# A change to a kernel

A Trainium2 kernel in raw Bass. Each change is traced through the code before it is run; then its result is given, and at the end why.

## The inputs

From the reference program:

~~~python
kernel_name = 'mk_cond_seq_d1_seqx_r4_af4df1'
~~~

The reference program's inputs, by name, type and shape:

~~~text
x: float32 [16, 256, 256]
cond_1024: float32 [16, 256]
L0_cond_ln_g: float32 [256]
L0_cond_ln_b: float32 [256]
L0_cond_Wg: float32 [256, 256]
L0_cond_bg: float32 [256]
L0_cond_Wb: float32 [256, 256]
L0_cond_bb: float32 [256]
L0_cond_Wqkv: float32 [768, 256]
L0_cond_bqkv: float32 [768]
L0_cond_Wp: float32 [256, 256]
L0_cond_bp: float32 [256]
L0_cond_W1: float32 [1024, 256]
L0_cond_b1: float32 [1024]
L0_cond_W2: float32 [256, 1024]
L0_cond_b2: float32 [256]
~~~

## The kernel

This version passes the check below.

~~~python
from contextlib import ExitStack
import concourse.bass as bass
from concourse import mybir
F32 = mybir.dt.float32
F32R = mybir.dt.float32r
F16 = mybir.dt.float16
BF16 = mybir.dt.bfloat16
ALU = mybir.AluOpType
ACT = mybir.ActivationFunctionType
AX = mybir.AxisListType
P = 128
B, N, D, H = 16, 256, 256, 16
HD = D // H
KT = D // P
TT = N // P
HH = H // 2
EPS = 1e-5
ROWS = 4 * HD + 2
VC = 2 * HD
LAG = 3
LEAD = 1
PR = 8
S_MT1, S_Q, S_K, S_MT0, S_AT, S_V, S_P, S_XT = 1, 2, 3, 7, 8, 8, 10, 13
WARM = 14
NSTK = 9
S_O1, S_O0 = 3, 11
def cond_block(nc, x, condT, vectors, WgT, WbT, WqkvT, WpT, bp, out):
    gb_dram = nc.dram_tensor("gb_rows", (B, 2 * D), F32, kind="Internal").ap()
    with ExitStack() as ctx:
        def sb(name, shape, dt=F32):
            return ctx.enter_context(nc.sbuf_tensor(name, shape, dt))
        def pb(name):
            return ctx.enter_context(nc.psum_tensor(name, [P, 512], F32))
        def sem(name):
            return ctx.enter_context(nc.semaphore(name))
        wqkv = sb("wqkv", [P, KT, 3 * D])
        wqkv_h = sb("wqkv_h", [P, KT, 3 * D], F32R)
        wqkv_l = sb("wqkv_l", [P, KT, 3 * D], F32R)
        wp = sb("wp", [P, KT, D])
        wp_h = sb("wp_h", [P, KT, D], F32R)
        wp_l = sb("wp_l", [P, KT, D], F32R)
        wg = sb("wg", [P, KT, D])
        wb = sb("wb", [P, KT, D])
        cond = sb("cond", [P, KT, B])
        vrows = sb("vrows", [7 * KT, P])
        vecs = sb("vecs", [P, 7, KT])
        row = sb("row", [1, 3 * D])
        row_l = sb("row_l", [1, 3 * D], F32R)
        rows = sb("rows", [P, 3 * D], F32R)
        ones_r = sb("ones_r", [P, N], F32R)
        ones = sb("ones", [P, P])
        ident = sb("ident", [P, P])
        zrows = sb("zrows", [2 * HH, N])
        zeros = sb("zeros", [P, 512], BF16)
        bv16 = sb("bv16", [P, KT])
        gT = sb("gT", [P, KT, B])
        bT = sb("bT", [P, KT, B])
        gfull = sb("gfull", [P, KT, B])
        bfull = sb("bfull", [P, KT, B])
        gbrow = sb("gbrow", [B, 2 * D])
        xa = sb("xa", [P, 2, TT, D])
        stats = sb("stats", [P, TT, 6])
        mv = sb("mv", [P, TT, 2])
        pause = sb("pause", [P, 1])
        vare = sb("vare", [P, 2, TT])
        rstd = sb("rstd", [P, 2, TT])
        minus_half = sb("minus_half", [P, 2, TT])
        xn = sb("xn", [P, TT, D])
        gcol = sb("gcol", [P, KT])
        bcol = sb("bcol", [P, KT])
        hT = sb("hT", [P, KT, N])
        hT_h = sb("hT_h", [P, 2, KT, N], F32R)
        hT_l = sb("hT_l", [P, 2, KT, N], F32R)
        qk_h = sb("qk_h", [P, 2, 2, 2, N], F32R)
        qk_l = sb("qk_l", [P, 2, 2, 2, N], F32R)
        qst = sb("qst", [P, 2, H, N], F32R)
        kst = sb("kst", [P, 2, H, N], F32R)
        v_st = sb("v_st", [P, 2, TT, H, VC])
        mx = sb("mx", [P, 2, 2, P])
        m_h = sb("m_h", [HH * TT, 2, P], F32R)
        m_l = sb("m_l", [HH * TT, 2, P], F32R)
        p32 = sb("p32", [P, PR, KT * N])
        oT = sb("oT", [P, 2, 2 * N])
        rec = sb("rec", [P, 2, TT, HH, 1])
        att = sb("att", [P, TT, D])
        aT_h = sb("aT_h", [P, KT, N], F32R)
        aT_l = sb("aT_l", [P, KT, N], F32R)
        xd = sb("xd", [P, 2, TT, D])
        gb = sb("gb", [P, 2, 2 * D])
        h1 = sb("h1", [P, TT, D])
        stats2 = sb("stats2", [P, TT, 6])
        mv2 = sb("mv2", [P, TT, 2])
        h1b = sb("h1b", [P, TT, D])
        y = sb("y", [P, 2, TT, D])
        st_ps = [pb("st0"), pb("st1")]
        sa_ps = [pb("sa0"), pb("sa1")]
        pv_ps = [pb("pv0"), pb("pv1")]
        m0, m1 = pb("m0"), pb("m1")
        small_in = sem("small_in")
        wqkv_in = sem("wqkv_in")
        wp_in = sem("wp_in")
        x_in = [sem("x_in0"), sem("x_in1")]
        xd_in = [sem("xd_in0"), sem("xd_in1")]
        stack_in = [[sem(f"stack_in{g}{p}") for p in range(2)] for g in range(2)]
        max_in = [[sem(f"max_in{g}{p}") for p in range(2)] for g in range(2)]
        ones_in = sem("ones_in")
        qk_row_in = sem("qk_row_in")
        out_row_in = sem("out_row_in")
        y_out = [sem("y_out0"), sem("y_out1")]
        gb_out = sem("gb_out")
        ident_zero = sem("ident_zero")
        ident_ready = sem("ident_ready")
        zeros_ready = sem("zeros_ready")
        pad_k_zero = sem("pad_k_zero")
        pad_1_zero = sem("pad_1_zero")
        rows_zero = sem("rows_zero")
        mx_zero = sem("mx_zero")
        pad_v_zero = sem("pad_v_zero")
        wqkvh_ready = sem("wqkvh_ready")
        wph_ready = sem("wph_ready")
        wqkvl_ready = sem("wqkvl_ready")
        wpl_ready = sem("wpl_ready")
        vecT_done = sem("vecT_done")
        vecs_ready = sem("vecs_ready")
        bv16_ready = sem("bv16_ready")
        gammaT_done = sem("gammaT_done")
        gT_ready = sem("gT_ready")
        gfull_ready = sem("gfull_ready")
        gbrow_done = sem("gbrow_done")
        gbrow_ready = sem("gbrow_ready")
        brow_done = sem("brow_done")
        brow_ready = sem("brow_ready")
        rowh_ready = sem("rowh_ready")
        rowl_ready = sem("rowl_ready")
        consts_ready = sem("consts_ready")
        v_step = sem("v_step")
        rstd_ready = sem("rstd_ready")
        xn_ready = sem("xn_ready")
        xnT_done = sem("xnT_done")
        hT_ready = sem("hT_ready")
        hTh_ready = sem("hTh_ready")
        hTl_ready = sem("hTl_ready")
        gcol_ready = sem("gcol_ready")
        q_done = sem("q_done")
        k_done = sem("k_done")
        qh_ready = sem("qh_ready")
        kh_ready = sem("kh_ready")
        ql_ready = sem("ql_ready")
        kl_ready = sem("kl_ready")
        v_done = sem("v_done")
        v_ready = sem("v_ready")
        sa_done = sem("sa_done")
        max_done = sem("max_done")
        mT_done = sem("mT_done")
        mh_ready = sem("mh_ready")
        ml_ready = sem("ml_ready")
        st_done = sem("st_done")
        exp_done = sem("exp_done")
        pv_done = sem("pv_done")
        oT_ready = sem("oT_ready")
        o_done = sem("o_done")
        rec_ready = sem("rec_ready")
        att_ready = sem("att_ready")
        attT_done = sem("attT_done")
        aTh_ready = sem("aTh_ready")
        aTl_ready = sem("aTl_ready")
        proj_done = sem("proj_done")
        h1_ready = sem("h1_ready")
        ln2_step = sem("ln2_step")
        h1b_ready = sem("h1b_ready")
        y_ready = sem("y_ready")
        def wait(eng, s, value):
            if value > 0:
                eng.wait_ge(s, value)
        def raw(ap):
            return ap.bitcast(F32)
        def has(a):
            return 0 <= a < B
        def first(a):
            return a == 0
        def half(a):
            return a // 2
        def par(a):
            return a % 2
        def steps(body, first=-2, last=B + 1):
            for b in range(first, last):
                body(b)
        x_t = x.rearrange("b (p t) d -> b p t d", p=P)
        out_t = out.rearrange("b (p t) d -> b p t d", p=P)
        block = ctx.enter_context(nc.Block())
        @block.sync
        def _(sp):
            sp.dma_start(xa[:, 0], x_t[0]).then_inc(x_in[0], 16)
            for dst, src in [
                (vrows[:], vectors),
                (cond[:], condT.rearrange("(k p) n -> p k n", p=P)),
                (wg[:], WgT.rearrange("(k p) n -> p k n", p=P)),
                (wb[:], WbT.rearrange("(k p) n -> p k n", p=P)),
                (row[:, 0:2 * D], vectors[4 * KT:6 * KT, :].rearrange("(a r) n -> a (r n)", a=1)),
                (row[:, 2 * D:3 * D], bp.rearrange("(a n) -> a n", a=1)),
            ]:
                sp.dma_start(dst, src).then_inc(small_in, 16)
            sp.dma_start(wqkv[:], WqkvT.rearrange("(k p) n -> p k n", p=P)).then_inc(wqkv_in, 16)
            sp.dma_start(xa[:, 1], x_t[1]).then_inc(x_in[1], 16)
            sp.dma_start(wp[:], WpT.rearrange("(k p) n -> p k n", p=P)).then_inc(wp_in, 16)
            sp.wait_ge(rowl_ready, 1)
            sp.dma_start(raw(rows[1:2, 0:2 * D]), raw(row_l[:, 0:2 * D])).then_inc(qk_row_in, 16)
            sp.wait_ge(consts_ready, 4)
            sp.wait_ge(pad_k_zero, 1)
            sp.wait_ge(pad_1_zero, 2)
            sp.dma_start(raw(kst[4 * HD:ROWS]).rearrange("r p h n -> r (p h n)"), ones[:]).then_inc(ones_in, 16)
            sp.wait_ge(gbrow_ready, 1)
            sp.dma_start(gb_dram, gbrow[:]).then_inc(gb_out, 16)
            sp.wait_ge(rowl_ready, 2)
            sp.dma_start(raw(rows[1:2, 2 * D:3 * D]), raw(row_l[:, 2 * D:3 * D])).then_inc(out_row_in, 16)
            sp.wait_ge(gb_out, 16)
            def stack(a, g, t):
                if not has(a):
                    return
                if first(a):
                    sp.wait_ge(pad_v_zero, 1)
                wait(sp, st_done, 16 * (a - 2) + HH * (g + 1))
                wait(sp, (ql_ready, kl_ready)[t], 1 * a + 1)
                s, p = stack_in[g][par(a)], par(a)
                dst, hi, lo = (qst, kst)[t], qk_h[:, p, t, g, :], qk_l[:, p, t, g, :]
                for r, src in enumerate((hi, lo, hi, lo) if t == 0 else (hi, hi, lo, lo)):
                    sp.dma_start(raw(dst[r * HD:(r + 1) * HD, p, g * HH:(g + 1) * HH, :]),
                                 raw(src)).then_inc(s, 16)
                if t == 0:
                    sp.dma_start(raw(qst[4 * HD:ROWS, p, g * HH:(g + 1) * HH, :]), zrows[:]).then_inc(s, 16)
            def maxima(a, g):
                if not has(a):
                    return
                wait(sp, ml_ready, 2 * a + g + 1)
                p = par(a)
                for r, m in ((0, m_h), (1, m_l)):
                    sp.dma_start(raw(qst[4 * HD + r:4 * HD + r + 1, p, g * HH:(g + 1) * HH, :])
                                 .rearrange("a h (t n) -> a (h t) n", t=TT),
                                 raw(m[:, g, :])).then_inc(max_in[g][p], 16)
            def step(b):
                stack(b + 1, 1, 0)
                stack(b + 1, 1, 1)
                maxima(b, 1)
                if has(b + 4):
                    wait(sp, xn_ready, 1 * (b + 2) + 1)
                    sp.dma_start(xa[:, par(b + 4)], x_t[b + 4]).then_inc(x_in[par(b + 4)], 16)
                stack(b + 2, 0, 0)
                maxima(b + 1, 0)
                stack(b + 2, 0, 1)
                if has(b):
                    wait(sp, y_ready, 1 * (b - 2) + 1)
                    sp.dma_start(xd[:, par(b)], x_t[b]).then_inc(xd_in[par(b)], 16)
                    sp.dma_start(gb[:, par(b)], gb_dram[b].rearrange("(a n) -> a n", a=1)
                                 .broadcast_to([P, 2 * D])).then_inc(xd_in[par(b)], 16)
                if has(b - 2):
                    wait(sp, y_ready, 1 * (b - 2) + 1)
                    sp.dma_start(out_t[b - 2], y[:, par(b - 2)]).then_inc(y_out[par(b - 2)], 16)
            steps(step, last=B + 2)
            for p in range(2):
                sp.wait_ge(y_out[p], 16 * (B // 2))
        @block.gpsimd
        def _(pool):
            pool.memset(ident[:], 0.0).then_inc(ident_zero, 1)
            pool.wait_ge(ident_zero, 1)
            pool.affine_select(out=ident[:], in_=ident[:], compare_op=ALU.not_equal, fill=1.0, base=0,
                               pattern=[[-1, P]], channel_multiplier=1).then_inc(ident_ready, 1)
            def step(b):
                for h in range(H):
                    if h == 4:
                        one, two = has(b + 3), has(b - 2)
                        if one:
                            wait(pool, v_step, 3 * (b + 3) + 3)
                            wait(pool, xn_ready, 1 * (b + 3))
                        if two:
                            wait(pool, ln2_step, 4 * (b - 2) + 3)
                            wait(pool, y_ready, 1 * (b - 2))
                        which = slice(0 if one else 1, 2 if two else 1)
                        pool.tensor_tensor(rstd[:, which], vare[:, which], minus_half[:, which],
                                           ALU.pow).then_inc(rstd_ready, 1)
                    if h == 1 and has(b - 2):
                        wait(pool, h1_ready, 1 * (b - 2) + 1)
                        wait(pool, y_ready, 1 * (b - 3) + 1)
                        pool.tensor_tensor(h1b[:], h1[:],
                                           gb[:, par(b - 2), D:2 * D].rearrange("p (a n) -> p a n", a=1)
                                           .broadcast_to([P, TT, D]), ALU.add).then_inc(h1b_ready, 1)
            pool.memset(raw(kst[:, 0]), 0.0).then_inc(pad_k_zero, 1)
            pool.memset(raw(rows[:]), 0.0).then_inc(rows_zero, 1)
            pool.memset(mx[:].rearrange("p a g c -> p (a g c)"), 0.0).then_inc(mx_zero, 1)
            step(-3)
            steps(step, last=B + 2)
        @block.scalar
        def _(act):
            def high_h(a, k):
                if not has(a):
                    return
                wait(act, xnT_done, 1 * a + 1)
                wait(act, v_done, 1 * (a - 2) + 1)
                nc.scalar.activation(hT_h[:, par(a), k, :], m0[:, k * N:(k + 1) * N], ACT.Identity,
                                     bias=bcol[:, k:k + 1], scale=gcol[:, k:k + 1]).then_inc(hTh_ready, 1)
            def high_max(a, g, ps):
                wait(act, mT_done, 2 * a + g + 1)
                wait(act, max_in[g][1 - par(a)], 32 * half(a - 1) + 32)
                nc.scalar.activation(m_h[:, g, :], ps[0:HH * TT, 0:P], ACT.Copy, scale=-1.0).then_inc(mh_ready, 1)
            def evict_out(a, g):
                if not has(a):
                    return
                wait(act, pv_done, 4 * a + 2 * g + 2)
                wait(act, o_done, 2 * (a - 1) + g + 1)
                nc.scalar.activation(oT[:, g, :], pv_ps[g][:], ACT.Copy).then_inc(oT_ready, 1)
            def step(b):
                for h in range(H):
                    if h == S_O1:
                        evict_out(b - 1, 1)
                    if h == S_O0:
                        evict_out(b, 0)
                    if h == S_Q + 4 and has(b + 2):
                        a = b + 2
                        wait(act, q_done, 1 * a + 1)
                        wait(act, stack_in[1][par(a)], 16 * NSTK * half(a))
                        wait(act, stack_in[0][par(a)], 16 * NSTK * half(a))
                        nc.scalar.activation(qk_h[:, par(a), 0].rearrange("p g n -> p (g n)"), m0[:],
                                             ACT.Copy).then_inc(qh_ready, 1)
                    if h == S_K + 4 and has(b + 2):
                        a = b + 2
                        wait(act, k_done, 1 * a + 1)
                        nc.scalar.activation(qk_h[:, par(a), 1].rearrange("p g n -> p (g n)"), m1[:],
                                             ACT.Copy).then_inc(kh_ready, 1)
                    if h == S_AT + 1 and has(b - 1):
                        wait(act, attT_done, 1 * (b - 1) + 1)
                        wait(act, proj_done, 1 * (b - 2) + 1)
                        nc.scalar.activation(aT_h[:].rearrange("p k n -> p (k n)"), m1[:],
                                             ACT.Copy).then_inc(aTh_ready, 1)
                    if h == S_V + 4 and has(b + 1):
                        a = b + 1
                        wait(act, v_done, 1 * a + 1)
                        wait(act, pv_done, 4 * (a - 1))
                        nc.scalar.activation(v_st[:, par(a), :, :, 0:HD],
                                             m0[:].rearrange("p (t h d) -> p t h d", t=TT, h=H),
                                             ACT.Copy).then_inc(v_ready, 1)
                    if h == S_MT1 + 1 and has(b):
                        high_max(b, 1, m1)
                    if h == S_MT0 + 1 and has(b + 1):
                        high_max(b + 1, 0, m0)
                    if h == S_XT + 1 and has(b + 3):
                        a = b + 3
                        wait(act, xnT_done, 1 * a + 1)
                        wait(act, gcol_ready, 1 * a + 1)
                        wait(act, hTl_ready, 1 * a)
                        for k in range(KT):
                            o = nc.scalar.activation(hT[:, k, :], m0[:, k * N:(k + 1) * N], ACT.Identity,
                                                     bias=bcol[:, k:k + 1], scale=gcol[:, k:k + 1])
                        o.then_inc(hT_ready, 1)
                    if h == 15:
                        high_h(b + 3, 0)
                        high_h(b + 3, 1)
                    if has(b):
                        i = 16 * b + h
                        wait(act, st_done, i + 1)
                        if h % 4 == 0:
                            wait(act, pv_done, 4 * b + h // 4 + 1 - PR // 4)
                        nc.scalar.activation(p32[:, h % PR, :], st_ps[h % 2][:], ACT.Exp).then_inc(exp_done, 1)
            act.wait_ge(consts_ready, 1)
            for pad in (kst, qst):
                nc.scalar.activation(pad[:, 1].rearrange("p h n -> p (h n)"),
                                     ones[:, 0:1].broadcast_to([P, H * N]), ACT.Copy, scale=0.0).then_inc(pad_1_zero, 1)
            act.wait_ge(wqkv_in, 16)
            nc.scalar.activation(wqkv_h[:], wqkv[:], ACT.Copy).then_inc(wqkvh_ready, 1)
            step(-3)
            act.wait_ge(wp_in, 16)
            nc.scalar.activation(wp_h[:], wp[:], ACT.Copy).then_inc(wph_ready, 1)
            steps(step)
        @block.vector
        def _(dve):
            def maximum(a, h):
                if not has(a):
                    return
                wait(dve, sa_done, 16 * a + h + 1)
                wait(dve, mT_done, 2 * (a - 2) + h // HH + 1)
                if first(a) and h == 0:
                    dve.wait_ge(mx_zero, 1)
                dve.tensor_reduce(mx[:, par(a), h // HH, (h % HH) * TT:(h % HH + 1) * TT],
                                  sa_ps[h % 2][:].rearrange("p (t n) -> p t n", t=TT),
                                  AX.X, ALU.max).then_inc(max_done, 1)
            def low_max(a, g):
                if not has(a):
                    return
                wait(dve, mh_ready, 2 * a + g + 1)
                dve.scalar_tensor_tensor(out=m_l[:, g, :], in0=(m0 if g == 0 else m1)[0:HH * TT, 0:P], scalar=-1.0,
                                         in1=m_h[:, g, :], op0=ALU.mult, op1=ALU.subtract).then_inc(ml_ready, 1)
            def normalise(a, g, stage):
                if not has(a):
                    return
                sums = pv_ps[g][:].rearrange("p (t h d) -> p t h d", t=TT, h=HH)
                if stage == 0:
                    wait(dve, o_done, 2 * a + g + 1)
                    dve.reciprocal(rec[:, g], sums[:, :, :, HD:HD + 1]).then_inc(rec_ready, 1)
                if stage == 1:
                    wait(dve, rec_ready, 2 * a + g + 1)
                    wait(dve, attT_done, 1 * (a - 1) + 1)
                    dve.tensor_tensor(att[:, :, g * P:(g + 1) * P].rearrange("p t (h d) -> p t h d", h=HH),
                                      sums[:, :, :, 0:HD], rec[:, g].broadcast_to([P, TT, HH, HD]),
                                      ALU.mult).then_inc(att_ready, 1)
            def low_qk(a, t, ps, hi_ready, lo_ready):
                if not has(a):
                    return
                wait(dve, hi_ready, 1 * a + 1)
                if t == 0:
                    wait(dve, stack_in[1][par(a)], 16 * NSTK * half(a))
                    wait(dve, stack_in[0][par(a)], 16 * NSTK * half(a))
                dve.tensor_tensor(qk_l[:, par(a), t].rearrange("p g n -> p (g n)"), ps[:],
                                  qk_h[:, par(a), t].rearrange("p g n -> p (g n)"),
                                  ALU.subtract).then_inc(lo_ready, 1)
            def norm1(a, stage):
                if not has(a):
                    return
                if stage == 0:
                    wait(dve, x_in[par(a)], 16 * (half(a) + 1))
                    for t in range(TT):
                        o = dve.bn_stats(stats[:, t, :], xa[:, par(a), t, :])
                    o.then_inc(v_step, 1)
                if stage == 1:
                    wait(dve, v_step, 3 * a + 1)
                    dve.memset(pause[:], 0.0)
                    for t in range(TT):
                        o = dve.bn_aggr(mv[:, t, :], stats[:, t, :])
                    o.then_inc(v_step, 1)
                if stage == 2:
                    wait(dve, v_step, 3 * a + 2)
                    dve.tensor_scalar(vare[:, 0], mv[:, :, 1], EPS, None, ALU.add).then_inc(v_step, 1)
                if stage == 3:
                    wait(dve, rstd_ready, 1 * a + 1)
                    wait(dve, xnT_done, 1 * a)
                    for t in range(TT):
                        o = dve.tensor_scalar(xn[:, t, :], xa[:, par(a), t, :], mv[:, t, 0:1], rstd[:, 0, t:t + 1],
                                              ALU.subtract, ALU.mult)
                    o.then_inc(xn_ready, 1)
                if stage == 4:
                    wait(dve, hTh_ready, 2 * a)
                    dve.tensor_copy(gcol[:], gfull[:, :, a])
                    dve.tensor_copy(bcol[:], bfull[:, :, a]).then_inc(gcol_ready, 1)
            def low_h(a, in_set_up=False):
                if not has(a) or first(a) != in_set_up:
                    return
                wait(dve, hTh_ready, 2 * a + 2)
                dve.tensor_tensor(hT_l[:, par(a)], hT[:], hT_h[:, par(a)], ALU.subtract).then_inc(hTl_ready, 1)
            def low_att(a):
                if not has(a):
                    return
                wait(dve, aTh_ready, 1 * a + 1)
                dve.tensor_tensor(aT_l[:].rearrange("p k n -> p (k n)"), m1[:],
                                  aT_h[:].rearrange("p k n -> p (k n)"), ALU.subtract).then_inc(aTl_ready, 1)
            def residual(a, stage):
                if not has(a):
                    return
                if stage == 0:
                    wait(dve, proj_done, 1 * a + 1)
                    wait(dve, xd_in[par(a)], 32 * (half(a) + 1))
                    wait(dve, h1b_ready, 1 * a)
                    dve.tensor_tensor(h1[:].rearrange("p t n -> p (t n)"), m1[:],
                                      xd[:, par(a)].rearrange("p t n -> p (t n)"), ALU.add).then_inc(h1_ready, 1)
                if stage == 1:
                    wait(dve, h1_ready, 1 * a + 1)
                    for t in range(TT):
                        o = dve.bn_stats(stats2[:, t, :], h1[:, t, :])
                    o.then_inc(ln2_step, 1)
                if stage == 2:
                    wait(dve, ln2_step, 4 * a + 1)
                    dve.memset(pause[:], 0.0)
                    for t in range(TT):
                        o = dve.bn_aggr(mv2[:, t, :], stats2[:, t, :])
                    o.then_inc(ln2_step, 1)
                if stage == 3:
                    wait(dve, ln2_step, 4 * a + 2)
                    dve.tensor_scalar(vare[:, 1], mv2[:, :, 1], EPS, None, ALU.add).then_inc(ln2_step, 1)
                if stage == 4:
                    wait(dve, y_out[par(a)], 16 * half(a))
                    for t in range(TT):
                        o = dve.scalar_tensor_tensor(out=y[:, par(a), t, :], in0=h1[:, t, :], scalar=mv2[:, t, 0:1],
                                                     in1=gb[:, par(a), 0:D], op0=ALU.subtract, op1=ALU.mult)
                    o.then_inc(ln2_step, 1)
                if stage == 5:
                    wait(dve, ln2_step, 4 * a + 4)
                    wait(dve, rstd_ready, 1 * a + 6)
                    wait(dve, h1b_ready, 1 * a + 1)
                    for t in range(TT):
                        o = dve.scalar_tensor_tensor(out=y[:, par(a), t, :], in0=y[:, par(a), t, :],
                                                     scalar=rstd[:, 1, t:t + 1], in1=h1b[:, t, :],
                                                     op0=ALU.mult, op1=ALU.add)
                    o.then_inc(y_ready, 1)
            def step(b):
                between = {
                    (0, 0): [lambda: residual(b - 2, 2)],
                    (0, 1): [lambda: low_h(b + 2), lambda: residual(b - 2, 3)],
                    (2, 0): [lambda: norm1(b + 3, 0), lambda: low_max(b, 1)],
                    (2, 1): [lambda: norm1(b + 3, 1)],
                    (4, 0): [lambda: residual(b - 2, 4), lambda: norm1(b + 3, 2)],
                    (5, 0): [lambda: normalise(b - 1, 1, 0)],
                    (5, 1): [lambda: normalise(b - 1, 1, 1)],
                    (6, 1): [lambda: low_qk(b + 2, 0, m0, qh_ready, ql_ready)],
                    (7, 1): [lambda: low_qk(b + 2, 1, m1, kh_ready, kl_ready)],
                    (8, 1): [lambda: low_max(b + 1, 0), lambda: residual(b - 2, 5)],
                    (9, 1): [lambda: low_att(b - 1)],
                    (11, 0): [lambda: norm1(b + 3, 3)],
                    (11, 1): [lambda: norm1(b + 3, 4)],
                    (13, 0): [lambda: normalise(b, 0, 0)],
                    (13, 1): [lambda: normalise(b, 0, 1)],
                    (14, 1): [lambda: residual(b - 1, 0)],
                    (15, 0): [lambda: residual(b - 1, 1)],
                }
                for h in range(H):
                    for part in between.get((h, 0), []):
                        part()
                    i = h + LEAD
                    maximum(b + 1 + i // H, i % H)
                    for part in between.get((h, 1), []):
                        part()
            dve.memset(ones[:], 1.0).then_inc(consts_ready, 1)
            dve.memset(minus_half[:], -0.5).then_inc(consts_ready, 1)
            dve.memset(raw(ones_r[:]), 1.0).then_inc(consts_ready, 1)
            dve.memset(zrows[:], 0.0).then_inc(consts_ready, 1)
            dve.memset(v_st[:, :, :, :, HD:VC].rearrange("p a t h d -> p (a t h) d"), D ** 0.5).then_inc(consts_ready, 1)
            dve.memset(raw(qst[:, 0]), 0.0).then_inc(pad_v_zero, 1)
            dve.memset(zeros[:], 0.0).then_inc(zeros_ready, 1)
            for stage in range(3):
                norm1(0, stage)
            dve.wait_ge(small_in, 16 * 6)
            dve.wait_ge(rows_zero, 1)
            dve.tensor_copy(rows[0:1, 0:2 * D], row[:, 0:2 * D]).then_inc(rowh_ready, 1)
            norm1(0, 3)
            dve.wait_ge(rowh_ready, 1)
            dve.tensor_tensor(row_l[:, 0:2 * D], row[:, 0:2 * D], rows[0:1, 0:2 * D],
                              ALU.subtract).then_inc(rowl_ready, 1)
            dve.wait_ge(vecT_done, 1)
            dve.tensor_copy(vecs[:].rearrange("p v k -> p (v k)"), pv_ps[0][:, 0:7 * KT]).then_inc(vecs_ready, 1)
            dve.wait_ge(vecs_ready, 1)
            dve.tensor_scalar(bv16[:], vecs[:, 6, :], D ** -0.5, None, ALU.mult).then_inc(bv16_ready, 1)
            dve.wait_ge(gammaT_done, 1)
            for k in range(KT):
                dve.tensor_scalar(gT[:, k, :], pv_ps[1][:, 16 * k:16 * k + B], vecs[:, 2, k:k + 1], None, ALU.add)
                o = dve.tensor_scalar(bT[:, k, :], pv_ps[1][:, 32 + 16 * k:32 + 16 * k + B], vecs[:, 3, k:k + 1],
                                      None, ALU.add)
            o.then_inc(gT_ready, 1)
            dve.wait_ge(gT_ready, 1)
            for k in range(KT):
                dve.tensor_scalar(gfull[:, k, :], gT[:, k, :], vecs[:, 0, k:k + 1], None, ALU.mult)
                o = dve.scalar_tensor_tensor(out=bfull[:, k, :], in0=gT[:, k, :], scalar=vecs[:, 1, k:k + 1],
                                             in1=bT[:, k, :], op0=ALU.mult, op1=ALU.add)
            o.then_inc(gfull_ready, 1)
            dve.wait_ge(gfull_ready, 1)
            norm1(0, 4)
            dve.wait_ge(wqkvh_ready, 1)
            dve.tensor_tensor(wqkv_l[:], wqkv[:], wqkv_h[:], ALU.subtract).then_inc(wqkvl_ready, 1)
            low_h(0, in_set_up=True)
            dve.wait_ge(gbrow_done, 1)
            dve.tensor_copy(gbrow[:], st_ps[0][0:B, :]).then_inc(gbrow_ready, 1)
            dve.wait_ge(wph_ready, 1)
            dve.tensor_tensor(wp_l[:], wp[:], wp_h[:], ALU.subtract).then_inc(wpl_ready, 1)
            out_bias = slice(2 * D, 3 * D)
            dve.wait_ge(brow_done, 1)
            dve.tensor_copy(row[:, out_bias], st_ps[1][0:1, 0:D]).then_inc(brow_ready, 1)
            dve.wait_ge(brow_ready, 1)
            dve.tensor_copy(rows[0:1, out_bias], row[:, out_bias]).then_inc(rowh_ready, 1)
            dve.wait_ge(rowh_ready, 2)
            dve.tensor_tensor(row_l[:, out_bias], row[:, out_bias], rows[0:1, out_bias],
                              ALU.subtract).then_inc(rowl_ready, 1)
            steps(step, last=B + 2)
        @block.tensor
        def _(pe):
            def mm(o, l, r, start, stop):
                return nc.tensor.matmul(o, l, r, start=start, stop=stop)
            def parts(o, l_h, l_l, r_h, r_l, k, bias=None):
                if bias and k == 0:
                    mm(o, *bias, True, False)
                for n, (l, r) in enumerate(((l_h, r_h), (l_l, r_h), (l_h, r_l))):
                    last = mm(o, l, r, not bias and k == 0 and n == 0, k == KT - 1 and n == 2)
                return last
            def project_qk(a, t, ps, done, quarter):
                p, g, k = par(a), quarter // KT, quarter % KT
                c = t * D + g * P
                o = parts(ps[:, g * N:(g + 1) * N], wqkv_h[:, k, c:c + P], wqkv_l[:, k, c:c + P],
                          hT_h[:, p, k, :], hT_l[:, p, k, :], k, (rows[:, c:c + P], ones_r[:]))
                if quarter == 3:
                    o.then_inc(done, 1)
            def project_v(a, quarter):
                p, t, k = par(a), quarter // KT, quarter % KT
                o = parts(m0[:, t * D:(t + 1) * D], hT_h[:, p, k, t * P:(t + 1) * P],
                          hT_l[:, p, k, t * P:(t + 1) * P], wqkv_h[:, k, 2 * D:3 * D],
                          wqkv_l[:, k, 2 * D:3 * D], k)
                if quarter == 3:
                    o.then_inc(v_done, 1)
            def project_out(quarter):
                t, k = quarter // KT, quarter % KT
                o = parts(m1[:, t * D:(t + 1) * D], aT_h[:, k, t * P:(t + 1) * P],
                          aT_l[:, k, t * P:(t + 1) * P], wp_h[:, k, :], wp_l[:, k, :], k,
                          (ones_r[:, 0:P], rows[:, 2 * D:3 * D]))
                if quarter == 3:
                    o.then_inc(proj_done, 1)
            def scores_max(a, h):
                if not has(a):
                    return
                p = par(a)
                if first(a) and h == 0:
                    pe.wait_ge(ones_in, 16)
                    pe.wait_ge(pad_k_zero, 1)
                    pe.wait_ge(pad_1_zero, 2)
                    pe.wait_ge(pad_v_zero, 1)
                if h % HH == 0:
                    wait(pe, stack_in[h // HH][p], 16 * NSTK * (half(a) + 1))
                wait(pe, max_done, 16 * a + h - 1)
                for t in range(TT):
                    o = mm(sa_ps[h % 2][:, t * N:(t + 1) * N], qst[:, p, h, t * P:(t + 1) * P],
                           kst[:, p, h, :], True, True)
                o.then_inc(sa_done, 1)
            def scores(b, h):
                p = par(b)
                if first(b) and h < 2:
                    pe.wait_ge(brow_ready, 1)
                if h % HH == 0:
                    wait(pe, max_in[h // HH][p], 32 * (half(b) + 1))
                wait(pe, exp_done, 16 * b + h - 1)
                for t in range(TT):
                    o = mm(st_ps[h % 2][:, t * N:(t + 1) * N], kst[:, p, h, t * P:(t + 1) * P],
                           qst[:, p, h, :], True, True)
                o.then_inc(st_done, 1)
            def weigh(b, q):
                p, g, c = par(b), q // 2, q % 2 * N
                wait(pe, exp_done, 16 * b + 4 * q + 4)
                if q == 0:
                    wait(pe, v_ready, 1 * b + 1)
                if q % 2 == 0:
                    wait(pe, att_ready, 2 * b + g - 1)
                for k in range(TT):
                    for j in range(4):
                        h = 4 * q + j
                        o = mm(pv_ps[g][32 * j:32 * j + VC, c:c + N], v_st[:, p, k, h, :],
                               p32[:, h % PR, k * N:(k + 1) * N], k == 0, k == TT - 1)
                o.then_inc(pv_done, 1)
            def out_by_token(a, g):
                if not has(a):
                    return
                wait(pe, oT_ready, 2 * a + g + 1)
                for t in range(TT):
                    for c in range(2):
                        o = nc.tensor.transpose(pv_ps[g][:, t * N + c * P:t * N + (c + 1) * P],
                                                oT[:, g, c * N + t * P:c * N + (t + 1) * P], ident[:])
                o.then_inc(o_done, 1)
            def warm_up(n):
                for _ in range(n):
                    mm(sa_ps[1][:], zeros[:, 0:P], zeros[:], True, True)
            def transpose_max(a, g, ps):
                if not has(a):
                    return
                wait(pe, max_done, 16 * a + HH * (g + 1))
                nc.tensor.transpose(ps[:, 0:P], mx[:, par(a), g, :], ident[:]).then_inc(mT_done, 1)
            def step(b):
                for h in range(H):
                    if h == H - LEAD and first(b + 2):
                        pe.wait_ge(zeros_ready, 1)
                        warm_up(WARM)
                    if has(b):
                        scores(b, h)
                    i = h + LEAD
                    scores_max(b + 1 + i // H, i % H)
                    a, j = (b, h - LAG) if h >= LAG else (b - 1, h - LAG + H)
                    if has(a) and j % 4 == 3:
                        weigh(a, j // 4)
                    if h == S_O1 + 1:
                        out_by_token(b - 1, 1)
                    if h == S_O0 + 1:
                        out_by_token(b, 0)
                    if h == S_MT1 and has(b):
                        if has(b - 2):
                            wait(pe, h1_ready, 1 * (b - 2) + 1)
                        else:
                            wait(pe, kl_ready, b + 2)
                        transpose_max(b, 1, m1)
                    if S_Q <= h < S_Q + 4 and has(b + 2):
                        if h == S_Q:
                            wait(pe, hTl_ready, 1 * (b + 2) + 1)
                        project_qk(b + 2, 0, m0, q_done, h - S_Q)
                    if S_K <= h < S_K + 4 and has(b + 2):
                        if h == S_K:
                            wait(pe, ml_ready, 2 * b + 2)
                        project_qk(b + 2, 1, m1, k_done, h - S_K)
                    if h == S_MT0 and has(b + 1):
                        wait(pe, ql_ready, (1 * (b + 2) + 1) if has(b + 2) else B)
                        transpose_max(b + 1, 0, m0)
                    if h == S_AT and has(b - 1):
                        wait(pe, att_ready, 2 * (b - 1) + 2)
                        wait(pe, kl_ready, (1 * (b + 2) + 1) if has(b + 2) else B)
                        for t in range(TT):
                            for k in range(KT):
                                o = nc.tensor.transpose(m1[:, k * N + t * P:k * N + (t + 1) * P],
                                                        att[:, t, k * P:(k + 1) * P], ident[:])
                        o.then_inc(attT_done, 1)
                    if S_V <= h < S_V + 4 and has(b + 1):
                        if h == S_V:
                            wait(pe, ml_ready, 2 * (b + 1) + 1)
                            wait(pe, hTl_ready, 1 * (b + 1) + 1)
                        project_v(b + 1, h - S_V)
                    if S_P <= h < S_P + 4 and has(b - 1):
                        if h == S_P and first(b - 1):
                            pe.wait_ge(out_row_in, 16)
                            pe.wait_ge(wpl_ready, 1)
                        if h == S_P:
                            wait(pe, aTl_ready, 1 * (b - 1) + 1)
                        project_out(h - S_P)
                    if h == S_XT and has(b + 3):
                        wait(pe, xn_ready, 1 * (b + 3) + 1)
                        wait(pe, v_ready, 1 * (b + 1) + 1)
                        for t in range(TT):
                            for k in range(KT):
                                o = nc.tensor.transpose(m0[:, k * N + t * P:k * N + (t + 1) * P],
                                                        xn[:, t, k * P:(k + 1) * P], ident[:])
                        o.then_inc(xnT_done, 1)
            pe.wait_ge(small_in, 16 * 6)
            pe.wait_ge(ident_ready, 1)
            nc.tensor.transpose(pv_ps[0][:, 0:7 * KT], vrows[:], ident[0:7 * KT, 0:7 * KT]).then_inc(vecT_done, 1)
            for w, c in ((wg, 0), (wb, 32)):
                for m in range(KT):
                    for k in range(KT):
                        o = mm(pv_ps[1][:, c + 16 * m:c + 16 * m + B], w[:, k, m * P:(m + 1) * P], cond[:, k, :],
                               k == 0, k == KT - 1)
            o.then_inc(gammaT_done, 1)
            step(-3)
            pe.wait_ge(gfull_ready, 1)
            for i, w in enumerate((gfull, bfull)):
                for k in range(KT):
                    o = nc.tensor.transpose(st_ps[0][0:B, (2 * i + k) * P:(2 * i + k + 1) * P], w[:, k, :],
                                            ident[:])
            o.then_inc(gbrow_done, 1)
            pe.wait_ge(wp_in, 16)
            pe.wait_ge(bv16_ready, 1)
            for k in range(KT):
                mm(st_ps[1][0:1, 0:D], bv16[:, k:k + 1], wp[:, k, :], k == 0, False)
            mm(st_ps[1][0:1, 0:D], ones[0:1, 0:1], row[:, 2 * D:3 * D], False, True).then_inc(brow_done, 1)
            pe.wait_ge(wqkvl_ready, 1)
            pe.wait_ge(qk_row_in, 16)
            pe.wait_ge(consts_ready, 5)
            steps(step)
def kernel(**inputs):
    import concourse.bacc as bacc
    import numpy as np
    from concourse.bass_utils import run_bass_kernel_spmd
    nc = bacc.Bacc("TRN2", target_bir_lowering=False, num_devices=1)
    get = lambda name: np.asarray(inputs["L0_cond_" + name])
    def by_kind(w):
        w = w.reshape((H, HD, 3) + w.shape[1:])
        qk = np.moveaxis(w[:, :, :2].reshape((2, HH, HD, 2) + w.shape[3:]), 3, 0)
        return np.concatenate([np.swapaxes(qk, 2, 3).reshape((2 * D,) + w.shape[3:]),
                               w[:, :, 2].reshape((D,) + w.shape[3:])])
    arrays = {
        "x": np.asarray(inputs["x"]),
        "condT": np.asarray(inputs["cond_1024"]).T,
        "vectors": np.concatenate([get("ln_g"), get("ln_b"), get("bg"), get("bb"),
                                   by_kind(get("bqkv"))]).reshape(7 * KT, P),
        "WgT": get("Wg").T,
        "WbT": get("Wb").T,
        "WqkvT": by_kind(get("Wqkv")).T,
        "WpT": get("Wp").T, "bp": get("bp"),
    }
    arrays = {name + "_dram": np.ascontiguousarray(a) for name, a in arrays.items()}
    args = [nc.dram_tensor(name, a.shape, mybir.dt.from_np(a.dtype), kind="ExternalInput").ap()
            for name, a in arrays.items()]
    args.append(nc.dram_tensor("out_dram", (B, N, D), F32, kind="ExternalOutput").ap())
    cond_block(nc, *args)
    result = run_bass_kernel_spmd(nc, [arrays], core_ids=[0])
    return result.results[0]["out_dram"]
~~~

## The check

Each version is built for the chip and then run in the instruction-level simulator with its race detector on. The run must end, and the outputs must be finite and agree with the reference within bounds. A version can fail by a data race, a semaphore race, a deadlock, NaN or inf, wrong values, a read of memory that it has not written, or a refusal by the build. The simulator fills memory that was never written with NaN and refuses most reads of bytes that still belong to an earlier tile. The race detector takes semaphore waits and drains, with what follows from them, as order. Queue order serves between TensorE's matmuls and transposes, except in the row-tile case below; on another engine it does not order a compute instruction's write after an earlier compute instruction's read, whatever the distance. It also counts as data races, when nothing orders them, two engines on one PSUM bank and 32-partition quadrant, reads included; two matmuls from different row tiles of one tiling mode into one bank and quadrant; and two Pool instructions in which different Q7 cores both read or both write the same 16 partitions, the cores being counted from each operand's start partition. A wait on an engine's compute instruction covers its earlier compute instructions. Most reads of SBUF or PSUM bytes last written under another tensor's name are refused, padding included.

## Change 1, to the kernel above

~~~diff
--- before.py
+++ after.py
@@ -169,6 +169,7 @@
         ln2_step = sem("ln2_step")
         h1b_ready = sem("h1b_ready")
         y_ready = sem("y_ready")
+        y_step = sem("y_step")
         def wait(eng, s, value):
             if value > 0:
                 eng.wait_ge(s, value)
@@ -264,19 +265,51 @@
             pool.wait_ge(ident_zero, 1)
             pool.affine_select(out=ident[:], in_=ident[:], compare_op=ALU.not_equal, fill=1.0, base=0,
                                pattern=[[-1, P]], channel_multiplier=1).then_inc(ident_ready, 1)
+            def norm_x(a):
+                wait(pool, rstd_ready, 1 * a + 1)
+                wait(pool, xnT_done, 1 * a)
+                for t in range(TT):
+                    o = pool.tensor_scalar(xn[:, t, :], xa[:, par(a), t, :], mv[:, t, 0:1], rstd[:, 0, t:t + 1],
+                                           ALU.subtract, ALU.mult)
+                o.then_inc(xn_ready, 1)
+            def norm_y(a):
+                rows_y = lambda c: gb[:, par(a), c * D:(c + 1) * D].rearrange("p (a n) -> p a n", a=1) \
+                    .broadcast_to([P, TT, D])
+                wait(pool, rstd_ready, 1 * a + 6)
+                wait(pool, y_out[par(a)], 16 * half(a))
+                for t in range(TT):
+                    o = pool.tensor_scalar(y[:, par(a), t, :], h1[:, t, :], mv2[:, t, 0:1], rstd[:, 1, t:t + 1],
+                                           ALU.subtract, ALU.mult)
+                o.then_inc(y_step, 1)
+                wait(pool, y_step, 2 * a + 1)
+                pool.tensor_tensor(y[:, par(a)], y[:, par(a)], rows_y(0), ALU.mult).then_inc(y_step, 1)
+                wait(pool, y_step, 2 * a + 2)
+                wait(pool, h1b_ready, 1 * a + 1)
+                pool.tensor_tensor(y[:, par(a)], y[:, par(a)], h1b[:], ALU.add).then_inc(y_ready, 1)
+            def low_h(a):
+                if not has(a):
+                    return
+                wait(pool, hTh_ready, 2 * a + 2)
+                pool.tensor_tensor(hT_l[:, par(a)], hT[:], hT_h[:, par(a)], ALU.subtract).then_inc(hTl_ready, 1)
             def step(b):
                 for h in range(H):
+                    if h == 0:
+                        low_h(b + 2)
                     if h == 4:
                         one, two = has(b + 3), has(b - 2)
                         if one:
                             wait(pool, v_step, 3 * (b + 3) + 3)
                             wait(pool, xn_ready, 1 * (b + 3))
                         if two:
-                            wait(pool, ln2_step, 4 * (b - 2) + 3)
+                            wait(pool, ln2_step, 3 * (b - 2) + 3)
                             wait(pool, y_ready, 1 * (b - 2))
                         which = slice(0 if one else 1, 2 if two else 1)
                         pool.tensor_tensor(rstd[:, which], vare[:, which], minus_half[:, which],
                                            ALU.pow).then_inc(rstd_ready, 1)
+                    if h == 5 and has(b + 3) and not first(b + 3):
+                        norm_x(b + 3)
+                    if h == 6 and has(b - 2):
+                        norm_y(b - 2)
                     if h == 1 and has(b - 2):
                         wait(pool, h1_ready, 1 * (b - 2) + 1)
                         wait(pool, y_ready, 1 * (b - 3) + 1)
@@ -438,11 +471,6 @@
                     wait(dve, hTh_ready, 2 * a)
                     dve.tensor_copy(gcol[:], gfull[:, :, a])
                     dve.tensor_copy(bcol[:], bfull[:, :, a]).then_inc(gcol_ready, 1)
-            def low_h(a, in_set_up=False):
-                if not has(a) or first(a) != in_set_up:
-                    return
-                wait(dve, hTh_ready, 2 * a + 2)
-                dve.tensor_tensor(hT_l[:, par(a)], hT[:], hT_h[:, par(a)], ALU.subtract).then_inc(hTl_ready, 1)
             def low_att(a):
                 if not has(a):
                     return
@@ -455,7 +483,7 @@
                 if stage == 0:
                     wait(dve, proj_done, 1 * a + 1)
                     wait(dve, xd_in[par(a)], 32 * (half(a) + 1))
-                    wait(dve, h1b_ready, 1 * a)
+                    wait(dve, y_ready, 1 * a)
                     dve.tensor_tensor(h1[:].rearrange("p t n -> p (t n)"), m1[:],
                                       xd[:, par(a)].rearrange("p t n -> p (t n)"), ALU.add).then_inc(h1_ready, 1)
                 if stage == 1:
@@ -464,43 +492,27 @@
                         o = dve.bn_stats(stats2[:, t, :], h1[:, t, :])
                     o.then_inc(ln2_step, 1)
                 if stage == 2:
-                    wait(dve, ln2_step, 4 * a + 1)
+                    wait(dve, ln2_step, 3 * a + 1)
                     dve.memset(pause[:], 0.0)
                     for t in range(TT):
                         o = dve.bn_aggr(mv2[:, t, :], stats2[:, t, :])
                     o.then_inc(ln2_step, 1)
                 if stage == 3:
-                    wait(dve, ln2_step, 4 * a + 2)
+                    wait(dve, ln2_step, 3 * a + 2)
                     dve.tensor_scalar(vare[:, 1], mv2[:, :, 1], EPS, None, ALU.add).then_inc(ln2_step, 1)
-                if stage == 4:
-                    wait(dve, y_out[par(a)], 16 * half(a))
-                    for t in range(TT):
-                        o = dve.scalar_tensor_tensor(out=y[:, par(a), t, :], in0=h1[:, t, :], scalar=mv2[:, t, 0:1],
-                                                     in1=gb[:, par(a), 0:D], op0=ALU.subtract, op1=ALU.mult)
-                    o.then_inc(ln2_step, 1)
-                if stage == 5:
-                    wait(dve, ln2_step, 4 * a + 4)
-                    wait(dve, rstd_ready, 1 * a + 6)
-                    wait(dve, h1b_ready, 1 * a + 1)
-                    for t in range(TT):
-                        o = dve.scalar_tensor_tensor(out=y[:, par(a), t, :], in0=y[:, par(a), t, :],
-                                                     scalar=rstd[:, 1, t:t + 1], in1=h1b[:, t, :],
-                                                     op0=ALU.mult, op1=ALU.add)
-                    o.then_inc(y_ready, 1)
             def step(b):
                 between = {
                     (0, 0): [lambda: residual(b - 2, 2)],
-                    (0, 1): [lambda: low_h(b + 2), lambda: residual(b - 2, 3)],
+                    (0, 1): [lambda: residual(b - 2, 3)],
                     (2, 0): [lambda: norm1(b + 3, 0), lambda: low_max(b, 1)],
                     (2, 1): [lambda: norm1(b + 3, 1)],
-                    (4, 0): [lambda: residual(b - 2, 4), lambda: norm1(b + 3, 2)],
+                    (4, 0): [lambda: norm1(b + 3, 2)],
                     (5, 0): [lambda: normalise(b - 1, 1, 0)],
                     (5, 1): [lambda: normalise(b - 1, 1, 1)],
                     (6, 1): [lambda: low_qk(b + 2, 0, m0, qh_ready, ql_ready)],
                     (7, 1): [lambda: low_qk(b + 2, 1, m1, kh_ready, kl_ready)],
-                    (8, 1): [lambda: low_max(b + 1, 0), lambda: residual(b - 2, 5)],
+                    (8, 1): [lambda: low_max(b + 1, 0)],
                     (9, 1): [lambda: low_att(b - 1)],
-                    (11, 0): [lambda: norm1(b + 3, 3)],
                     (11, 1): [lambda: norm1(b + 3, 4)],
                     (13, 0): [lambda: normalise(b, 0, 0)],
                     (13, 1): [lambda: normalise(b, 0, 1)],
@@ -550,7 +562,6 @@
             norm1(0, 4)
             dve.wait_ge(wqkvh_ready, 1)
             dve.tensor_tensor(wqkv_l[:], wqkv[:], wqkv_h[:], ALU.subtract).then_inc(wqkvl_ready, 1)
-            low_h(0, in_set_up=True)
             dve.wait_ge(gbrow_done, 1)
             dve.tensor_copy(gbrow[:], st_ps[0][0:B, :]).then_inc(gbrow_ready, 1)
             dve.wait_ge(wph_ready, 1)
@@ -708,6 +719,8 @@
                     if h == S_XT and has(b + 3):
                         wait(pe, xn_ready, 1 * (b + 3) + 1)
                         wait(pe, v_ready, 1 * (b + 1) + 1)
+                        if first(b + 2):
+                            pe.wait_ge(ql_ready, 1)
                         for t in range(TT):
                             for k in range(KT):
                                 o = nc.tensor.transpose(m0[:, k * N + t * P:k * N + (t + 1) * P],
~~~

### Trace

1. Hunks in order.
- New semaphore `y_step`.
- Pool gains `norm_x` (writes `xn`; reads `xa`, `mv`, `rstd[:,0]`; increments `xn_ready`), `norm_y` (writes `y`; reads `h1`, `mv2`, `rstd[:,1]`, `gb`, `h1b`; increments `y_step`, `y_ready`) and `low_h` (writes `hT_l`; reads `hT`, `hT_h`; increments `hTl_ready`). They run at h = 5, 6 and 0. The `ln2_step` wait becomes `3*(b-2)+3`.
- DVE `low_h` is removed, with its wait on `hTh_ready`.
- DVE residual stage 0 waits on `y_ready >= a` instead of `h1b_ready >= a`.
- Stages 2 and 3 use a stride of 3. Stages 4 and 5 are removed, with their waits on `y_out`, `ln2_step`, `rstd_ready`, `h1b_ready`.
- The `between` table loses `low_h`, residual 4 and 5, and `norm1(b+3,3)`.
- The set-up `low_h(0)` is removed.
- PE waits `ql_ready >= 1` before the `xn` transposes into `m0` at b = -2.

2. Legality. All Pool operands are SBUF tensors, none in PSUM. Every one spans 128 partitions from partition 0, so each Q7 core keeps its own 16 partitions and the cross-core rule is not triggered. The Trainium skill does not say whether Pool accepts pointer scalars or a float32r output, so the verdict does not rest on that.

3. Counts. `ln2_step`: stages 1, 2, 3 give three per batch, so for a = 0 the waits 1, 2 and Pool's 3 match. `rstd_ready`: step b makes increment b+4. `norm_x(b+3)` waits b+4 and `norm_y(b-2)` waits (b-2)+6 = b+4, both this step's `pow`. `y_step`: two per batch, waits 2a+1 and 2a+2; for a = 15 these are 31 and 32. `hTl_ready`, `xn_ready` and `y_ready` get one per batch; `xn_ready` 1 comes from DVE set-up, and Pool's wait `xn_ready >= b+3` at b = -2 precedes `norm_x(1)`.

4. Start-up deadlock? Pool `low_h(0)` at step -2 needs `hTh_ready >= 2` from ACT `step(-3)`. That needs `xnT_done` 1 and `gcol_ready` 1. These come from PE `step(-3)` and DVE set-up, which need only `rstd_ready` 1 from Pool `step(-3)`. No cycle forms. DVE stage 0 for a (step a+1, h = 14) waits for `norm_y(a-1)` (Pool step a+1, h = 6), whose inputs come from earlier DVE points and `y_out` of a-3.

5. `hT` read in `low_h(a)`. ACT writes `hT` at h = 14 and `high_h` increments at h = 15; a wait on an engine's compute instruction covers its earlier compute instructions. ACT's rewrite waits `hTl_ready >= a`, which closes the write after read. The write of `hT_l[par(a)]` follows `hTh_ready` 2a+2, which follows `v_done >= a-1`, the last PE reader of batch a-2.

6. `mv` overwritten while Pool reads it? `norm_x(a)` reads `mv` in Pool step a-3. DVE `bn_aggr` for a+1 is in step a-2 at (2,1), with only `wait(dve, v_step, ...)`. A chain is needed. PE at step a-3, h = 13 waits `xn_ready >= a+1`. PE step a-2, h = 1 issues `scores_max(a-1, 2)`, and DVE `maximum(a-1, 2)` at h = 1 waits on its `sa_done`. This holds for a = 1 (batch 0, step -1) through a = 14, so the write is ordered. `vare[:,0]` at (4,0) comes later still, and `pow` precedes `norm_x` through `rstd_ready`.

7. `h1`, `mv2`, `vare[:,1]`, `h1b`, `gb`, `y`. Stage 0 waits `y_ready >= a`, which follows all reads of `norm_y(a-1)`. Stages 2 and 3 come later on DVE. The `h1b` write waits `y_ready >= b-2`. The `gb` read follows `xd_in` through `h1_ready`, and the SP rewrite waits `y_ready >= b-1`. `y` writes wait on `y_out`. `xn` writes wait `xnT_done >= a`. These all close.

8. `m0` at start-up. Before the change, DVE set-up held `low_h(0)`, with `wait hTh_ready >= 2`. PE `project_qk(0)` into `m0` waits `hTl_ready >= 1`, which Pool raises after `hTh_ready` 2. ACT's reads of `m0` therefore still precede it. At b = -2, h = 13 the `v_ready` wait is 0. Formerly `xn_ready` 2 came from DVE after `low_qk(0,0)`; the new `ql_ready >= 1` covers that read, and `qh_ready` with it.

9. `m0` at b = -1, h = 13: the wait is `v_ready >= 1`, ACT's read after `project_v(0)`. That in turn waited `ml_ready >= 1`. In the last steps, b = 12 waits `v_ready` 14, and nothing changed there.

10. `m1` and `kl_ready`. At b = -2, `project_qk(0,1)` has no wait (`ml_ready` -2), and nothing uses `m1` before it. At b = -1, `project_qk(1,1)` writes `m1` from h = 3 with the wait `ml_ready >= 2*(-1)+2 = 0`, which is skipped. Earlier readers of `m1` are ACT's `qk_h` copy (`kh_ready` 1) and DVE `low_qk(0,1)` at step -2, (7,1). Is that DVE read ordered? PE step -2, h = 15 runs `scores_max(0,0)`, which waits `stack_in[0][0] >= 144`. That count includes the DMAs of `stack(0,0,1)`, issued after `kl_ready >= 1`. This orders the read.

11. `xa` overwrite. SP step b writes `xa[par(b+4)]` after `xn_ready >= b+3`, that is `norm_x(b+2)`. DVE's `bn_stats` read of that batch precedes it through `v_step` 3a+3, which Pool waited on. Pool's read of `xa` follows `x_in` by the same chain.

12. `gcol`, `bcol`. `norm1(a,4)` waits `hTh_ready >= 2a`, which covers ACT's reads for a-1. For a = 1 the value is 2, so the removed set-up wait is not missed.

13. `rstd` rewrite: `pow` waits `xn_ready >= b+3` and `y_ready >= b-2`, covering both Pool readers. At b = 13 `one` is false and only `rstd[:,1]` is written. The two `tensor_scalar` per loop write disjoint t slices, and the last one's increment covers both.

14. `stats` write for a+1 at (2,0) after `bn_aggr(a)` read it. The former order was `wait(dve, v_step, 3a+2)` in stage 2, which remains. For `mv`: stage 2 read it, and the chain of step 6 passes through Pool's `v_step` 3a+3 wait. In the passing code stage 3 of a = 0 runs in set-up; `bn_aggr(1)` at step -2 must follow it. `norm1(0,3)` is followed by `rowl`, `vecs_ready` and `gT_ready` self-waits on later DVE instructions, which cover it.

15. Values. y = (h1-mean)·rstd·g + h1b is the same product in another order, a rounding-level change. `hT_l` is the same subtraction.

16. Weighing. No race, count mismatch or cycle was found. The riskiest new access is DVE's `bn_aggr` write to `mv` against Pool's read in `norm_x`. It is closed by PE's `wait(pe, xn_ready, 1 * (b + 3) + 1)` followed by DVE's `sa_done` wait. The remaining doubt is the builder's acceptance of the Pool operands. The forecast is a pass.

Verdict before the run: it passes the check (chance of passing: 77 in 100).

### Result

The version passed the check. It also gave the right result on a Trainium2 chip.

## Why change 1 passed

A near version failed with a data race:

~~~text
PsumBankConflict: PSUM bank conflict (core 0): PE WRITE(m0) and the earlier Activation READ(m0) both use PSUM bank 6, partitions 0-31, and nothing orders them: the earlier instruction is Activation instruction #9 and engine PE is only synchronized with Activation instructions through #8.
Prior Instruction I-1079 : ACT Activation wait:S[q_done]>=1 out=[dt.float32r@qk_h_set:[[2048, 128], [1, 512]]] in=[dt.float32@m0_set:[[512, 128], [1, 512]], 0, 1, 0] func=ActivationFunctionType.Copy  update:S[qh_ready]++1
[cut]
~~~

From that version to this one:

~~~diff
--- before.py
+++ after.py
@@ -294,5 +294,5 @@
             def step(b):
                 for h in range(H):
-                    if h == 0 and not first(b + 2):
+                    if h == 0:
                         low_h(b + 2)
                     if h == 4:
@@ -472,7 +472,4 @@
                     dve.tensor_copy(gcol[:], gfull[:, :, a])
                     dve.tensor_copy(bcol[:], bfull[:, :, a]).then_inc(gcol_ready, 1)
-            def low_h(a):
-                wait(dve, hTh_ready, 2 * a + 2)
-                dve.tensor_tensor(hT_l[:, par(a)], hT[:], hT_h[:, par(a)], ALU.subtract).then_inc(hTl_ready, 1)
             def low_att(a):
                 if not has(a):
@@ -566,5 +563,4 @@
             dve.wait_ge(wqkvh_ready, 1)
             dve.tensor_tensor(wqkv_l[:], wqkv[:], wqkv_h[:], ALU.subtract).then_inc(wqkvl_ready, 1)
-            low_h(0)
             dve.wait_ge(gbrow_done, 1)
             dve.tensor_copy(gbrow[:], st_ps[0][0:B, :]).then_inc(gbrow_ready, 1)
@@ -724,4 +720,6 @@
                         wait(pe, xn_ready, 1 * (b + 3) + 1)
                         wait(pe, v_ready, 1 * (b + 1) + 1)
+                        if first(b + 2):
+                            pe.wait_ge(ql_ready, 1)
                         for t in range(TT):
                             for k in range(KT):
~~~

The weakest place was bank `m0` at b = -2. There PE's `xn` transposes wait on `xn_ready >= 2` and on `v_ready >= 0`, which `wait` skips. In the original kernel the second `xn_ready` came from DVE's `norm1(1, 3)` at (11, 0). That followed `low_qk(0, 0)` at (6, 1) and its wait on `qh_ready >= 1`, so it covered both readers of `m0`. Once `norm_x` raises `xn_ready` on Pool, that chain is gone.

`if first(b + 2): pe.wait_ge(ql_ready, 1)` restores it, because `ql_ready` 1 follows DVE's read of `m0` and ACT's `qh_ready` copy. From b = -1 on, the `ql_ready` wait at `S_MT0` and the `v_ready` wait give the order.

The near version lacked these lines. Its message names the ACT copy from `m0` into `qk_h` as instruction #9, with PE synchronized only through #8. By count, #8 is likely the `wp_h` copy, reached through `wph_ready`, `v_step` 6, `pow` and `norm_x(1)`. The PE write is cut from the message. It is likely the `xn` transpose, the only PE write to `m0` in that step after `project_qk`.

The rule comes from the message and from the Trainium skill, "PSUM — Partial Sum Buffer": two engines must not touch one bank and quadrant unordered. The near version on a chip: not run.

The trace in hindsight. Step 8 decided it: the skipped `v_ready` wait, the lost DVE source of `xn_ready` 2, and `ql_ready >= 1` as the closing line.

Step 14 is false in "`rowl`, `vecs_ready` and `gT_ready` self-waits". DVE never waits on `rowl_ready`; only SP does. The `vecs_ready` wait closes that read.

Step 11's "that is `norm_x(b+2)`" is false at b = -2, where `xn_ready` 1 comes from DVE's set-up `norm1(0, 3)`; the order still holds.

Step 16 ranked the `mv` write riskiest, while the fault that a run showed lay at `m0`. The build and the chip result settle step 2's doubt: Pool took these pointer scalars and the float32r `hT_l` output.

To carry over. When an instruction that increments a semaphore moves to another engine, list the earlier waits on the old engine that the increment also carried, and check each waiter on the first trips, where its other waits evaluate to zero and are skipped.
